# A change to a kernel

A Trainium2 kernel in Tile for eight cores. Each change is traced through the code before it is run; then its result is given, and at the end why.

## The inputs

From the reference program:

~~~python
kernel_name = 'mk_adj_ffn_d2_adj_256_33987d'
~~~

The reference program's inputs, by name, type and shape, before any split over the cores:

~~~text
x: bfloat16 [64, 256, 256]
adj: bfloat16 [64, 256, 256]
L0_gnn_theta: bfloat16 [256, 256]
L0_gnn_W_h: bfloat16 [256, 256]
L0_gnn_W_t: bfloat16 [256, 256]
L0_gnn_b_t: bfloat16 [256]
L0_ffn_W_ih: bfloat16 [1024, 256]
L0_ffn_W_hh: bfloat16 [1024, 256]
L0_ffn_b_ih: bfloat16 [1024]
L0_ffn_b_hh: bfloat16 [1024]
L0_ffn_W_lin: bfloat16 [2, 256]
L0_ffn_b_lin: bfloat16 [2]
L0_ffn_fw_att: bfloat16 [1, 256]
L0_ffn_bw_att: bfloat16 [1, 256]
L1_gnn_W: bfloat16 [256, 256]
L1_gnn_b: bfloat16 [256]
L1_ffn_Wt: bfloat16 [1024, 256]
L1_ffn_bt: bfloat16 [1024]
L1_ffn_sl_cvx: bfloat16 [1024, 8]
L1_ffn_of_cvx: bfloat16 [1024, 8]
L1_ffn_sl_ccv: bfloat16 [1024, 8]
L1_ffn_of_ccv: bfloat16 [1024, 8]
L1_ffn_alpha: bfloat16 [1024]
L1_ffn_Wc: bfloat16 [256, 1024]
L1_ffn_bc: bfloat16 [1024]
L1_ffn_Wg: bfloat16 [256, 1024]
L1_ffn_bg: bfloat16 [1024]
L1_ffn_Wd: bfloat16 [1024, 256]
L1_ffn_bd: bfloat16 [256]
~~~

## The kernel

This version passes the check below. Parts that the changes do not touch are left out, as marked.

~~~python
import concourse.bass as bass
import concourse.tile as tile
from concourse import mybir
from concourse.masks import make_identity
BF = mybir.dt.bfloat16
F32 = mybir.dt.float32
AF = mybir.ActivationFunctionType
OP = mybir.AluOpType
AX = mybir.AxisListType
PSUM = bass.MemoryType.PSUM
DRAM = bass.MemoryType.DRAM
NB = 8
N = 256
T = NB * N
NT = T // 512
HC = 1024
BIG = 1.0e30
def input_shard_spec():
    ax = ("core_a", "core_b", "hbm")
    return {"x": (ax, None, None), "adj": (ax, None, None)}
def kernel(tc, ins, outs):
    nc = tc.nc
    out = outs[0]
    V, S, PE, G, SY = nc.vector, nc.scalar, nc.tensor, nc.gpsimd, nc.sync
    with tc.tile_pool(name="keep", bufs=1) as keep, tc.tile_pool(
        name="dram", bufs=1, space=DRAM
    ) as dram:
        ident = keep.tile([128, 128], BF, name="ident")
        make_identity(nc, ident[:])
        ones = keep.tile([128, 128], BF, name="ones")
        V.memset(ones[:], 1.0)
        n256 = keep.tile([128, 128], BF, name="n256")
        V.memset(n256[:], -1.0 / 256.0)
        c256 = keep.tile([128, 1], BF, name="c256")
        V.memset(c256[:], 1.0 / 256.0)
        mhalf = keep.tile([128, 16], F32, name="mhalf")
        V.memset(mhalf[:], -0.5)
        nident = keep.tile([128, 128], BF, name="nident")
        V.tensor_scalar(nident[:], ident[:], -1.0, None, OP.mult)
        cdiag = keep.tile([128, 128], BF, name="cdiag")
        V.tensor_tensor(cdiag[:], ident[:], n256[:], OP.add)
        dsel = keep.tile([128, 129], BF, name="dsel")
        V.memset(dsel[:], 0.0)
        V.tensor_copy(dsel[:, 0:128], ident[:])
        V.tensor_tensor(dsel[:, 1:129], dsel[:, 1:129], ident[:], OP.subtract)
        dselq = keep.tile([128, 33], BF, name="dselq")
        for j in range(4):
            V.tensor_copy(dselq[32 * j:32 * j + 32, :], dsel[32 * j:32 * j + 32, 32 * j:32 * j + 33])
        for j in range(1, 4):
            V.tensor_copy(dselq[32 * j:32 * j + 32, 0:1], ident[32 * j:32 * j + 32, 32 * j:32 * j + 1])
        xnT = keep.tile([128, 2, T], BF, name="xnT")
        cst = keep.tile([128, 8], F32, name="cst")
        ap_ = keep.tile([128, 8, 16], F32, name="ap_")
        lo_ = keep.tile([128, 8, 16], F32, name="lo_")
        hi_ = keep.tile([128, 8, 16], F32, name="hi_")
        wd = keep.tile([128, 8, 128], F32, name="wd")
        w2f = keep.tile([128, 8, 128], F32, name="w2f")
        wb = keep.tile([128, 3, 256], F32, name="wb")
        w0 = keep.tile([128, 8], F32, name="w0")
        def colload(pool, name, nm, k, eng=None):
            raw = pool.tile([128, k], BF, name=nm + "_r")
            with nc.allow_non_contiguous_dma(reason="small vector"):
                (eng or G).dma_start(raw[:], ins[name].rearrange("(k p) -> p k", p=128))
            t = pool.tile([128, k], F32, name=nm)
            V.tensor_copy(t[:], raw[:])
            return t
        def rsqrt(dst, src):
            G.tensor_tensor(dst, src, mhalf[:, 0:src.shape[-1]], OP.pow)
        with tc.tile_pool(name="res", bufs=1) as res:
            xT = res.tile([128, 2, T], F32, name="xT")
            adjT = res.tile([128, NB, 2, N], BF, name="adjT")
            disB = res.tile([128, T], BF, name="disB")
            discol = res.tile([128, 16], F32, name="discol")
            W1c = res.tile([128, 2, 256], BF, name="W1c")
            b1tb = res.tile([128, 2, NB], F32, name="b1tb")
            tb = res.tile([128, 2, NB], F32, name="tb")
            with tc.tile_pool(name="lw", bufs=1) as lw, tc.tile_pool(name="pw", bufs=3) as aw:
                wihT = lw.tile([128, 2, 1024], BF, name="wihT")
                whhT = lw.tile([128, 2, 1024], BF, name="whhT")
                brow = lw.tile([2, 1024], BF, name="brow")
                xnat = lw.tile([128, 16, 256], BF, name="xnat")
                anat = lw.tile([128, 16, 256], BF, name="anat")
                Fa = lw.tile([128, 16, 256], BF, name="Fa")
                xr = ins["x"].rearrange("b (h p) d -> p (b h) d", p=128)
                ar = ins["adj"].rearrange("b (h p) d -> p (b h) d", p=128)
                for i in range(4):
                    SY.dma_start(xnat[:, 4 * i:4 * i + 4, :], xr[:, 4 * i:4 * i + 4, :])
                for i in range(4):
                    S.dma_start(anat[:, 4 * i:4 * i + 4, :], ar[:, 4 * i:4 * i + 4, :])
                Wcat = lw.tile([128, 2, 3, 256], BF, name="Wcat")
                for q, nm in enumerate(("theta", "W_h", "W_t")):
                    SY.dma_start(Wcat[:, :, q, :], ins["L0_gnn_" + nm].rearrange("(k p) e -> p k e", p=128))
                btr = lw.tile([1, 256], BF, name="btr")
                SY.dma_start(btr[:], ins["L0_gnn_b_t"][:].unsqueeze(0))
                raws = []
                for nm in ("W_ih", "W_hh"):
                    raw = lw.tile([128, 8, 256], BF, name="raw" + nm)
                    SY.dma_start(raw[:], ins["L0_ffn_" + nm].rearrange("(g p) d -> p g d", p=128))
                    raws.append(raw)
                SY.dma_start(brow[0:1, :], ins["L0_ffn_b_ih"][:].unsqueeze(0))
                SY.dma_start(brow[1:2, :], ins["L0_ffn_b_hh"][:].unsqueeze(0))
                W1 = lw.tile([128, 2, 256], BF, name="W1")
                SY.dma_start(W1[:], ins["L1_gnn_W"].rearrange("(k p) e -> p k e", p=128))
                ncol = lw.tile([128, 16], F32, name="ncol")
                mv = lw.tile([128, 2, 16, 2], F32, name="mv")
                rs = lw.tile([128, 2, 16], F32, name="rs")
                def transpose2(dst, src, tps, eng):
                    tp = tps.tile([128, 2, 256], BF, name="tp")
                    for h in range(2):
                        for k in range(2):
                            PE.transpose(tp[:, k, h * 128:(h + 1) * 128], src(h, k), ident[:])
                    if eng is S:
                        S.activation(dst, tp[:], AF.Copy)
                    else:
                        eng.tensor_copy(dst, tp[:])
                def ln_nat(src, tiles, xout):
                    n = len(tiles)
                    st = aw.tile([128, n, 6], F32, name="st")
                    vt = aw.tile([128, n], F32, name="vt")
                    rt = aw.tile([128, n], F32, name="rt")
                    mt = aw.tile([128, n, 2], F32, name="mt")
                    for a, i in enumerate(tiles):
                        yield "V", 0.34
                        V.bn_stats(st[:, a, :], src[:, i, :])
                    for a, i in enumerate(tiles):
                        yield "V", 0.08
                        V.bn_aggr(mt[:, a, :], st[:, a, :])
                    yield "V", 0.07
                    V.tensor_scalar(vt[:], mt[:, :, 1], 1e-5, None, OP.add)
                    yield "G", 1.0
                    rsqrt(rt[:], vt[:])
                    xn = aw.tile([128, n, 256], BF, name="xn")
                    for a, i in enumerate(tiles):
                        yield "V", 0.26
                        V.tensor_scalar(xn[:, a, :], src[:, i, :], mt[:, a, 0:1], rt[:, a:a + 1], OP.subtract, OP.mult)
                    xout.append(xn)
                def gnn0(h, wk, batch):
                    todo = []
                    def fin(pb, u, ex):
                        yield "V", 0.2
                        V.tensor_scalar(ex, ex, -1.0, None, OP.add)
                        yield "V", 0.34
                        V.tensor_tensor(u, u, ex, OP.max)
                        xv_ = xnat[:].rearrange("p (b h) d -> p h b d", h=2)[:, h, 2 * pb:2 * pb + 2, :]
                        yield "V", 0.34
                        V.tensor_tensor(xv_, xv_, u.rearrange("p (b d) -> p b d", b=2), OP.add)
                    if batch:
                        ua = lw.tile([128, 4, 512], BF, name="ua")
                        ea = lw.tile([128, 4, 512], BF, name="ea")
                    for pb in range(4):
                        pt = {}
                        for nm, q in (("het", 1), ("gt", 2)):
                            ps = wk.tile([128, 2, 256], F32, name="wk")
                            first = True
                            for bb in range(2):
                                i = 2 * (2 * pb + bb) + h
                                for k in range(2):
                                    yield "P", 0.11
                                    PE.matmul(ps[:, bb, :], xnT[:, k, i * 128:(i + 1) * 128], Wcat[:, k, q, :], start=first, stop=(q == 1 and k == 1), skip_group_check=True)
                                    first = False
                                if q == 2:
                                    yield "P", 0.11
                                    PE.matmul(ps[:, bb, :], ones[0:1, :], btr[:], start=False, stop=True, skip_group_check=True)
                            dst = aw.tile([128, 512], BF, name=nm)
                            yield "A", 0.57
                            S.activation(dst[:], ps[:].rearrange("p b d -> p (b d)"), AF.Copy if q == 1 else AF.Tanh, scale=1.0 if q == 1 else 0.5)
                            pt[nm] = dst
                        het, gate = pt["het"], pt["gt"]
                        ps = wk.tile([128, 2, 256], F32, name="wk")
                        first = True
                        for bb in range(2):
                            b = 2 * pb + bb
                            for j in range(2):
                                yield "P", 0.11
                                PE.matmul(ps[:, bb, :], adjT[:, b, j, h * 128:(h + 1) * 128], Fa[:, 2 * b + j, :], start=first, stop=(j == 1), skip_group_check=True)
                                first = False
                        if batch:
                            u, ex = ua[:, pb, :], ea[:, pb, :]
                        else:
                            u = aw.tile([128, 512], BF, name="u")[:]
                            ex = aw.tile([128, 512], BF, name="ex")[:]
                        yield "V", 0.2
                        V.tensor_scalar(gate[:], gate[:], 0.5, 0.5, OP.mult, OP.add)
                        for bb in range(2):
                            i = 2 * (2 * pb + bb) + h
                            yield "V", 0.33
                            V.scalar_tensor_tensor(u[:, bb * 256:(bb + 1) * 256], ps[:, bb, :], ncol[:, i:i + 1], het[:, bb * 256:(bb + 1) * 256], OP.mult, OP.subtract)
                        yield "V", 0.34
                        V.tensor_tensor(u, u, gate[:], OP.mult)
# ... lines 190 to 192 left out
                        V.tensor_scalar(ex, u, 0.0, None, OP.min)
                        if batch:
                            todo.append((pb, u, ex))
                        else:
                            yield "A", 0.57
                            S.activation(ex, ex, AF.Exp)
                            yield from fin(pb, u, ex)
                            yield from ln1(h, pb, wk)
                    if batch:
                        yield "A", 1.9
                        S.activation(ea[:], ea[:], AF.Exp)
                        for a in todo:
                            yield from fin(*a)
                            yield from ln1(h, a[0], wk)
                def ln1(h, pb, wk):
                    xo = []
                    yield from ln_nat(xnat, [2 * (2 * pb + bb) + h for bb in range(2)], xo)
                    tp = wk.tile([128, 2, 256], BF, name="wk")
                    for bb in range(2):
                        for k in range(2):
                            yield "P", 0.1
                            PE.transpose(tp[:, k, bb * 128:(bb + 1) * 128], xo[0][:, bb, k * 128:(k + 1) * 128], ident[:])
                    dst = x1nT[:].rearrange("p k (b h t) -> p k h b t", h=2, b=NB)[:, :, h, 2 * pb:2 * pb + 2, :]
                    if h:
                        for k in range(2):
                            yield "V", 0.34
                            V.tensor_copy(dst[:, k], tp[:, k].rearrange("p (b t) -> p b t", b=2))
                    else:
                        yield "A", 0.57
                        S.activation(dst, tp[:].rearrange("p k (b t) -> p k b t", b=2), AF.Copy)
                def run(gen):
                    for _ in gen:
                        pass
                x1nT = lw.tile([128, 2, T], BF, name="x1nT")
                with tc.tile_pool(name="aps", bufs=2, space=PSUM) as tps, tc.tile_pool(name="awk", bufs=6, space=PSUM) as wk:
                    acol = lw.tile([128, 16], F32, name="acol")
                    for q in range(4):
                        xo = []
                        run(ln_nat(xnat, list(range(4 * q, 4 * q + 4)), xo))
                        xn = xo[0]
                        for i in range(2):
                            a = 4 * q + 2 * i
                            transpose2(xnT[:, :, a * 128:(a + 2) * 128], lambda h, k: xn[:, 2 * i + h, k * 128:(k + 1) * 128], tps, S)
                    for b in range(NB):
                        for h in range(2):
                            junk = aw.tile([128, 256], BF, name="junk")
                            S.activation(junk[:], anat[:, 2 * b + h, :], AF.Abs, accum_out=acol[:, 2 * b + h:2 * b + h + 1])
                        tp = tps.tile([128, 2, 256], BF, name="tp")
                        for h in range(2):
                            for j in range(2):
                                PE.transpose(tp[:, j, h * 128:(h + 1) * 128], anat[:, 2 * b + h, j * 128:(j + 1) * 128], ident[:])
                        V.tensor_copy(adjT[:, b], tp[:])
                        if b % 4 == 3:
                            sl = slice(2 * b - 6, 2 * b + 2)
                            V.tensor_scalar(acol[:, sl], acol[:, sl], 1e-6, None, OP.add)
                            rsqrt(ncol[:, sl], acol[:, sl])
                    for raw, dst in zip(raws, (wihT, whhT)):
                        for g2 in range(4):
                            transpose2(dst[:, :, g2 * 256:(g2 + 1) * 256], lambda h, k: raw[:, 2 * g2 + h, k * 128:(k + 1) * 128], tps, V if g2 % 2 else S)
                    for i in range(16):
                        ps = wk.tile([128, 256], F32, name="wk")
                        for k in range(2):
                            PE.matmul(ps[:], xnT[:, k, i * 128:(i + 1) * 128], Wcat[:, k, 0, :], start=(k == 0), stop=(k == 1))
                        S.activation(Fa[:, i, :], ps[:], AF.Copy, scale=ncol[:, i:i + 1])
                    run(gnn0(0, wk, False))
                hs = lw.tile([128, N, 2, NB], BF, name="hs")
                with tc.tile_pool(name="lps", bufs=2, space=PSUM) as lps, tc.tile_pool(
                    name="lwk", bufs=1, space=PSUM
                ) as wk, tc.tile_pool(name="lcp", bufs=1, space=PSUM) as lcp, tc.tile_pool(
                    name="lt", bufs=3
                ) as lt, tc.tile_pool(name="c", bufs=1) as pc, tc.tile_pool(name="cw", bufs=2) as cw:
                    xv = x1nT[:].rearrange("p k (b t) -> p k t b", b=NB)
                    SG = 16
                    cc2 = lcp.tile([128, 2, 16, 2], F32, name="cc2")
                    V.memset(cc2[:], 0.0)
                    d0 = [pc.tile([128, 16, 2], F32, name=f"d0_{i}") for i in range(2)]
                    d1 = [pc.tile([128, 16, 2], F32, name=f"d1_{i}") for i in range(2)]
                    for i in range(2):
                        V.memset(d0[i][:], 0.0)
                    def row2(nm):
                        r = pc.tile([128, 2], BF, name=nm + "r")
                        with nc.allow_non_contiguous_dma(reason="small vector"):
                            SY.dma_start(r[:], ins["L0_ffn_" + nm].rearrange("o (k p) -> p (o k)", p=128))
                        return r
                    fwr, bwr = row2("fw_att"), row2("bw_att")
                    wl = pc.tile([128, 2, 2], BF, name="wl")
                    with nc.allow_non_contiguous_dma(reason="small matrix"):
                        for k in range(2):
                            SY.dma_start(wl[:, k, :], ins["L0_ffn_W_lin"][:, k * 128:(k + 1) * 128].rearrange("l p -> p l"))
                    bl = pc.tile([128, 2], BF, name="bl")
                    SY.dma_start(bl[:], ins["L0_ffn_b_lin"][:].unsqueeze(0).broadcast_to([128, 2]))
                    b1r = pc.tile([128, 2], BF, name="b1r")
                    with nc.allow_non_contiguous_dma(reason="small vector"):
                        SY.dma_start(b1r[:], ins["L1_gnn_b"].rearrange("(k p) -> p k", p=128))
                    wtb = pc.tile([128, 8, 256], BF, name="wtb")
                    SY.dma_start(wtb[:], ins["L1_ffn_Wt"].rearrange("(g p) d -> p g d", p=128))
                    cols = {}
                    for nm in ("alpha", "bt"):
                        cols[nm] = pc.tile([128, 8], BF, name=nm + "_r")
                        with nc.allow_non_contiguous_dma(reason="small vector"):
                            SY.dma_start(cols[nm][:], ins["L1_ffn_" + nm].rearrange("(k p) -> p k", p=128))
                    slof = {}
                    for nm in ("cvx", "ccv"):
                        for pre in ("sl_", "of_"):
                            slof[pre + nm] = pc.tile([128, 8, 8], BF, name="r" + pre + nm)
                            SY.dma_start(slof[pre + nm][:], ins["L1_ffn_" + pre + nm].rearrange("(g p) e -> p g e", p=128))
                    def residual():
                        for b in range(NB):
                            tp = wk.tile([128, 2, 256], BF, name="wk")
                            for h in range(2):
                                for k in range(2):
                                    yield "P", 0.1
                                    PE.transpose(tp[:, k, h * 128:(h + 1) * 128], xnat[:, 2 * b + h, k * 128:(k + 1) * 128], ident[:])
                            for k in range(2):
                                yield "V", 0.34
                                V.tensor_copy(xT[:, k, b * 256:(b + 1) * 256], tp[:, k])
                    def gnn1_consts():
                        cp = wk.tile([128, 16], F32, name="wk")
# ... lines 311 to 317 left out
                        dgc = pc.tile([128, 16], F32, name="dgc")
                        zc = pc.tile([128, 16], F32, name="zc")
# ... lines 320 to 330 left out
                        for j in range(NT):
                            ps = wk.tile([128, 512], F32, name="wk")
                            dgm = cw.tile([128, 4, 128], BF, name="dgm")
# ... lines 334 to 342 left out
                        ps = wk.tile([128, 2, 256], F32, name="wk")
# ... lines 344 to 352 left out
                    fw = pc.tile([128, 2], F32, name="fw")
                    bw = pc.tile([128, 2], F32, name="bw")
                    fb = pc.tile([128, 2], F32, name="fb")
                    nfw = pc.tile([128, 2], F32, name="nfw")
                    bd1 = pc.tile([128, 1], F32, name="bd1")
                    b1 = pc.tile([128, 2], F32, name="b1")
                    CTS = (64, 64, 64, 32, 16, 16)
                    scm = {}
                    for CT in sorted(set(CTS)):
                        scm[CT] = pc.tile([128, NB, CT], BF, name=f"scm{CT}")
# ... lines 363 to 378 left out
                    def mix(t1, CT):
# ... lines 380 to 383 left out
                        ps = wk.tile([128, n], F32, name="wk")
# ... lines 385 to 390 left out
                        mask = cw.tile([128, CT, NB], BF, name="mask")
                        yield "V", 0.07 + n * 0.001
                        V.tensor_scalar(mask[:].rearrange("p t b -> p (t b)"), ps[:], bd1[:, 0:1], 0.0, OP.add, OP.is_gt)
                        for k in range(2):
                            w = cw.tile([128, NB, CT], F32, name=f"w{k}")
# ... lines 396 to 400 left out
                            m2 = cw.tile([128, CT, NB], BF, name=f"m2{k}")
                            yield "V", 0.2
                            V.tensor_scalar(m2[:], mask[:], nfw[:, k:k + 1], 2.0, OP.mult, OP.add)
                            m3 = cw.tile([128, NB, CT], F32, name=f"m3{k}")
                            yield en, n * 0.002
                            E.tensor_tensor(m3[:].rearrange("p b t -> p t b"), m2[:], hs[:, tsl, k, :], OP.mult)
                            inc = cw.tile([128, NB, CT], F32, name=f"inc{k}")
# ... lines 408 to 415 left out
                    def hull():
# ... lines 417 to 426 left out
                        bt = pc.tile([128, 8], F32, name="bt")
                        yield "V", 0.1
                        V.tensor_copy(bt[:], cols["bt"][:])
                        sp = pc.tile([128, 2, 8], F32, name="sp")
# ... lines 431 to 433 left out
                        jlt = pc.tile([128, 8, 8], F32, name="jlt")
# ... lines 435 to 438 left out
                        k0 = pc.tile([128, 2, 8], F32, name="k0")
                        for q, nm in ((0, "cvx"), (1, "ccv")):
                            ab = []
                            for pre in ("sl_", "of_"):
                                d_ = pc.tile([128, 8, 8], F32, name="s" + pre + nm)
# ... lines 444 to 447 left out
                            tmp = pc.tile([128, 8, 8], F32, name="tmpl")
# ... lines 449 to 453 left out
                            dead = pc.tile([128, 8, 8], F32, name="dead")
                            M = 4
                            for g in range(0, 8, M):
                                gs = slice(g, g + M)
                                def t64(nm_):
                                    return pc.tile([128, M, 8, 8], F32, name=nm_)
# ... lines 460 to 506 left out
                            rb = pc.tile([128, 8, 8], BF, name="rb")
# ... lines 508 to 511 left out
                            live = pc.tile([128, 8, 8], F32, name="live")
# ... lines 513 to 519 left out
                        c0 = pc.tile([128, 8, 16], F32, name="c0")
# ... lines 521 to 530 left out
                        def __init__(self, gens):
                            self.gens = list(gens)
                            self.cur = None
                            self.pend = None
                        def peek(self, t):
                            while self.pend is None:
                                if self.cur is None:
                                    k = next((i for i, (r, _) in enumerate(self.gens) if r <= t), None)
                                    if k is None:
                                        return None
                                    self.cur = self.gens.pop(k)[1]
                                self.pend = next(self.cur, None)
                                if self.pend is None:
                                    self.cur = None
                            return self.pend
# ... lines 546 to 563 left out
                        def drain(self, t):
                            while self.unit(t, 1e9) is not None:
                                pass
                    def xproj(t0, banks):
                        banks["fo"] = lps.tile([128, 2, SG, 16], F32, name="pfo")
                        banks["g"] = lps.tile([128, SG, 16], F32, name="pg")
                        banks["i"] = lps.tile([128, SG, 16], F32, name="pi")
# ... lines 571 to 581 left out
                    def flat(ap):
                        return ap.rearrange("p a b -> p (a b)")
# ... lines 584 to 592 left out
                    ET = mybir.EngineType
                    with tc.manual_schedule(engines={ET.PE, ET.Activation, ET.DVE}):
# ... lines 595 to 598 left out
                        for t in range(N):
# ... lines 600 to 611 left out
                            def rec(ps, gts):
                                if t == 0:
                                    return
                                for gi, g in enumerate(gts):
                                    gs = slice(g * 128, (g + 1) * 128)
                                    for k in range(2):
                                        PE.matmul(ps[:, gi * 8:(gi + 1) * 8], whhT[:, k, gs], hs[:, t - 1, k, :], start=False, stop=(k == 1), skip_group_check=True)
                            rec(pfo[:, 0, s_], (2, 3))
                            sf = lt.tile([128, 16], F32, name="sf")
# ... lines 621 to 626 left out
                            so = lt.tile([128, 16], F32, name="so")
# ... lines 628 to 630 left out
                            th = lt.tile([128, 16], F32, name="lth")
                            S.activation(th[:], cur[:, :, 1], AF.Tanh)
                            V.tensor_tensor(hs[:, t].rearrange("p k b -> p (k b)"), so[:], th[:], OP.mult)
                            if nxg is not None:
                                for _ in range(2):
                                    next(nxg, None)
                            if t + 1 < N:
                                e = early.unit(t, 0.5)
                                if e is None:
                                    e = main.unit(t, 0.5)
                                if e != "V":
# ... lines 642 to 645 left out
                    for k in range(2):
                        V.tensor_scalar(tb[:, k, :], carry[k], bw[:, k:k + 1], None, OP.mult)
                        V.tensor_scalar(b1tb[:, k, :], tb[:, k, :], b1[:, k:k + 1], None, OP.add)
            x3 = keep.tile([128, 2, T], BF, name="x3")
            xdr = dram.tile([128, 2, T], BF, name="xdr")
            XQ = keep.tile([128, 8, 512], BF, name="XQ")
            with tc.tile_pool(name="ew", bufs=2) as ew, tc.tile_pool(name="eps", bufs=1, space=PSUM) as eps:
                def center_sq(src, var):
                    ce = eps.tile([128, 2, 512], F32, name="ce", bufs=2)
                    for k in range(2):
                        for q in range(2):
                            PE.matmul(ce[:, k, :], (cdiag if q == k else n256)[:], src[:, q, :], start=(q == 0), stop=(q == 1))
                    sq = ew.tile([128, 2, 512], BF, name="sq")
                    S.activation(sq[:], ce[:], AF.Square)
                    vp = eps.tile([128, 4], F32, name="vp")
                    for i in range(4):
                        for k in range(2):
                            PE.matmul(vp[:, i:i + 1], sq[:, k, i * 128:(i + 1) * 128], c256[:], start=(i == 0 and k == 0), stop=(k == 1), skip_group_check=True)
                    V.tensor_scalar(var, vp[:], 1e-5, None, OP.add)
                    return ce
                for j in range(NT):
                    js = slice(j * 512, (j + 1) * 512)
                    xb = ew.tile([128, 2, 512], BF, name="xb")
                    for k in range(2):
                        for bb in range(2):
                            b = 2 * j + bb
                            V.tensor_scalar(xb[:, k, bb * 256:(bb + 1) * 256], xT[:, k, b * 256:(b + 1) * 256], tb[:, k, b:b + 1], None, OP.add)
                    vt = ew.tile([128, 4], F32, name="vt")
                    center_sq(xb[:], vt[:])
                    sc = ew.tile([128, 4], F32, name="sc")
                    rsqrt(sc[:], vt[:])
                    G.tensor_tensor(sc[:], sc[:], discol[:, 4 * j:4 * j + 4], OP.mult)
                    F = ew.tile([128, 4, 256], BF, name="F")
                    for i in range(4):
                        if i % 2 == 0:
                            ps = eps.tile([128, 2, 256], F32, name="Fp")
                        for k in range(2):
                            PE.matmul(ps[:, i % 2, :], xb[:, k, i * 128:(i + 1) * 128], W1c[:, k, :], start=(i % 2 == 0 and k == 0), stop=(k == 1), skip_group_check=True)
                        S.activation(F[:, i, :], ps[:, i % 2, :], AF.Copy, scale=sc[:, i:i + 1])
                    for e in range(2):
                        es = slice(e * 128, (e + 1) * 128)
                        ps = eps.tile([128, 512], F32, name="ag")
                        first = True
                        for bb in range(2):
                            for m in range(2):
                                PE.matmul(ps[:, bb * 256:(bb + 1) * 256], F[:, 2 * bb + m, es], adjT[:, 2 * j + bb, m, :], start=first, stop=False, skip_group_check=True)
                                first = False
                            for m in range(2):
                                PE.matmul(ps[:, bb * 256 + m * 128:bb * 256 + (m + 1) * 128], F[:, 2 * bb + m, es], ident[:], start=False, stop=(m == 1), skip_group_check=True)
                        u = ew.tile([128, 512], F32, name="u")
                        V.tensor_tensor(u[:], ps[:], disB[:, js], OP.mult)
                        for bb in range(2):
                            b = 2 * j + bb
                            V.scalar_tensor_tensor(x3[:, e, b * 256:(b + 1) * 256], u[:, bb * 256:(bb + 1) * 256], b1tb[:, e, b:b + 1], xT[:, e, b * 256:(b + 1) * 256], OP.add, OP.add)
                    vt = ew.tile([128, 4], F32, name="vt")
                    ce = center_sq(x3[:, :, js], vt[:])
                    rc = ew.tile([128, 4], F32, name="rc")
                    rsqrt(rc[:], vt[:])
                    ps = eps.tile([128, 512], F32, name="rp")
                    for i in range(4):
                        dgm = ew.tile([128, 128], BF, name="dgm")
                        V.tensor_scalar(dgm[:], ident[:], rc[:, i:i + 1], None, OP.mult)
                        PE.matmul(ps[:, i * 128:(i + 1) * 128], ones[:], dgm[:], start=(i == 0), stop=True, skip_group_check=True)
                    rsb = ew.tile([128, 512], BF, name="rsb")
                    S.activation(rsb[:], ps[:], AF.Copy)
                    V.tensor_tensor(xnT[:, :, js], ce[:], rsb[:].unsqueeze(1).broadcast_to([128, 2, 512]), OP.mult)
                    dlt = ew.tile([128, 512], BF, name="dlt")
                    V.tensor_tensor(dlt[:], xnT[:, 1, js], xnT[:, 0, js], OP.subtract)
                    SY.dma_start(xdr[:, 0, js], dlt[:])
                    SY.dma_start(xdr[:, 1, js], xnT[:, 0, js])
                    for k in range(2):
                        for q in range(4):
                            (SY if k else G).dma_start(XQ[32 * j:32 * j + 32, 4 * k + q, :], xnT[32 * q:32 * q + 32, k, js])
        with tc.tile_pool(name="f", bufs=1) as pf:
            TT = pf.tile([128, 8, T], BF, name="TT")
            TF = TT[:].rearrange("p g t -> p (g t)")
            with tc.tile_pool(name="xb", bufs=3) as pxb, tc.tile_pool(
                name="y", bufs=3
            ) as py, tc.tile_pool(name="r", bufs=3) as pr:
                OFS = 2 * T + HC
                dve_tiles = [(2, HC)] + [(g, 0) for g in range(3, 8)]
                def dve_pair(p):
                    xd = pxb.tile([128, 2, T], BF, name="xd")
                    SY.dma_start(xd[:], xdr[p:p + 1, :, :].broadcast_to([128, 2, T]))
                    if p == 0:
                        yb, ya, yc = TF[:, OFS:4 * T], TF[:, 4 * T:6 * T], TF[:, 6 * T:8 * T]
                    else:
                        yb = py.tile([128, 2 * T - HC], BF, name="yb")[:]
                        ya = py.tile([128, 2 * T], BF, name="ya")[:]
                        yc = py.tile([128, 2 * T], BF, name="yc")[:]
                    xX = xd[:, 1, :]
                    for dst, c0_, tiles in ((yc, 0, ((6, 0, T), (7, 0, T))), (ya, 0, ((4, 0, T), (5, 0, T))), (yb, 0, ((2, HC, T), (3, 0, T)))):
                        o = 0
                        for g, a0, a1 in tiles:
                            V.tensor_scalar(dst[:, o:o + a1 - a0], xd[:, 0, a0:a1], wd[:, g, p:p + 1], w2f[:, g, p:p + 1], OP.max, OP.add)
                            o += a1 - a0
                    G.dma_start(ya.rearrange("p (a t) -> p a t", a=2), xdr[p:p + 1, 1, :].unsqueeze(1).broadcast_to([128, 2, T]), accum_op=OP.add)
                    G.dma_start(yb[:, 0:T - HC], xdr[p:p + 1, 1, HC:T].broadcast_to([128, T - HC]), accum_op=OP.add)
                    G.dma_start(yb[:, T - HC:], xdr[p:p + 1, 1, :].broadcast_to([128, T]), accum_op=OP.add)
                    ycv = yc.rearrange("p (a t) -> p a t", a=2)
                    G.tensor_tensor(ycv, ycv, xX.unsqueeze(1).broadcast_to([128, 2, T]), OP.add)
                    return yb, ya, yc
                def dve_max(ys):
                    yb, ya, yc = ys
                    for y, c0_, c1_ in ((ya, 4 * T, 6 * T), (yb, OFS, 4 * T), (yc, 6 * T, 8 * T)):
                        V.tensor_tensor(TF[:, c0_:c1_], TF[:, c0_:c1_], y, OP.max)
                def dve_stream():
                    lag = []
                    for p in range(128):
                        ys = dve_pair(p)
                        if p:
                            lag.append(ys)
                        if len(lag) > 2:
                            dve_max(lag.pop(0))
                        yield
                    for ys in lag:
                        dve_max(ys)
                def act_stream(tps):
                    regs = [tps.tile([128, T], F32, name=f"reg{g}") for g in range(2)]
                    def xq1(g, blk, c, first):
                        for j in range(4):
                            js = slice(32 * j, 32 * j + 32)
                            PE.matmul(regs[g][:, j * 512:(j + 1) * 512], dselq[js, c:c + 1].broadcast_to([32, 128]), XQ[js, blk, :], start=first, stop=False, skip_group_check=True, tile_position=(32 * j, 0))
                    def upd(g, d):
                        if d % 32 == 0:
                            xq1(g, d // 32 - 1, 32, False)
                            if d < 256:
                                xq1(g, d // 32, 0, False)
                        else:
                            xq1(g, d // 32, d % 32, d == 1)
                    for g in range(2):
                        upd(g, 1)
                    for d in range(1, 256):
                        for g in range(2):
                            r = pr.tile([128, T], BF, name="rr")
# ... lines 781 to 788 left out
                def act_stream2(tps):
                    regs = [tps.tile([128, 512], F32, name=f"rh{q}") for q in range(HC // 512)]
                    def upd(q, d):
                        qs = slice(q * 512, (q + 1) * 512)
                        if d % 128 == 0:
                            PE.matmul(regs[q][:], dsel[:, 128:129].broadcast_to([128, 128]), xnT[:, d // 128 - 1, qs], start=False, stop=False, skip_group_check=True)
                            if d < 256:
                                PE.matmul(regs[q][:], dsel[:, 0:1].broadcast_to([128, 128]), xnT[:, d // 128, qs], start=False, stop=False, skip_group_check=True)
                        else:
                            PE.matmul(regs[q][:], dsel[:, d % 128:d % 128 + 1].broadcast_to([128, 128]), xnT[:, d // 128, qs], start=(d == 1), stop=False, skip_group_check=True)
                    for q in range(HC // 512):
                        upd(q, 1)
                    for d in range(1, 256):
                        for q in range(HC // 512):
                            r = pr.tile([128, 512], BF, name="rr2")
# ... lines 804 to 811 left out
                def step(gen):
                    return next(gen, "end") != "end"
                with tc.tile_pool(name="tps", bufs=1, space=PSUM) as tps:
# ... lines 815 to 821 left out
                with tc.tile_pool(name="tps2", bufs=1, space=PSUM) as tps2:
# ... lines 823 to 827 left out
            with tc.tile_pool(name="g", bufs=1) as pg, tc.tile_pool(
                name="gw", bufs=2
            ) as gw, tc.tile_pool(name="gps", bufs=2, space=PSUM) as gps:
                Wc = pg.tile([128, 2, 1024], BF, name="Wc")
                SY.dma_start(Wc[:], ins["L1_ffn_Wc"].rearrange("(k p) e -> p k e", p=128))
                Wg = pg.tile([128, 2, 1024], BF, name="Wg")
                SY.dma_start(Wg[:], ins["L1_ffn_Wg"].rearrange("(k p) e -> p k e", p=128))
                Wd = pg.tile([128, 8, 256], BF, name="Wd")
# ... lines 836 to 839 left out
                bd = pg.tile([1, 256], BF, name="bd")
                SY.dma_start(bd[:], ins["L1_ffn_bd"][:].unsqueeze(0))
                dg = pg.tile([128, 8, 16, 128], BF, name="dg")
                H = 1024
                for h in range(2):
                    hsl = slice(h * H, (h + 1) * H)
                    fus = pg.tile([128, 8, H], BF, name="fus", bufs=2)
                    for g in range(8):
                        cl = gw.tile([128, H], BF, name="cl")
                        gt = gw.tile([128, H], BF, name="gt")
                        for W, bb, dst, fn, sc in ((Wc, bc, cl, AF.Gelu, 1.0), (Wg, bg, gt, AF.Tanh, 0.5)):
                            for q in range(2):
                                ps = gps.tile([128, 512], F32, name="fps")
# ... lines 853 to 856 left out
                        acc = gps.tile([128, H], F32, name="acc")
                        for e in range(16):
                            if h == 0:
                                S.activation(dg[:, g, e, :], ident[:], AF.Copy, scale=ap_[:, g, e:e + 1])
                            cz = gw.tile([128, H], BF, name="cz", bufs=4)
# ... lines 862 to 864 left out
                        tr = gw.tile([128, H], BF, name="tr")
# ... lines 866 to 869 left out
                    for hh in range(2):
                        ob = pg.tile([128, 4, 256], BF, name="ob", bufs=2)
                        for i in range(4):
                            o = hh * 512 + i * 128
                            ps = gps.tile([128, 256], F32, name="ops", bufs=2)
# ... lines 875 to 880 left out
                        every = dram.tile([128, 8, 1024], BF, name="every", bufs=4)
# ... lines 882 to 891 left out
~~~

## The check

Each version is built for the chip and then run in the instruction-level simulator with its race detector on. The run must end, and the outputs must be finite and agree with the reference within bounds. A version can fail by a data race, a semaphore race, a deadlock, NaN or inf, wrong values, a read of memory that it has not written, or a refusal by the build. The simulator fills memory that was never written with NaN and refuses most reads of bytes that still belong to an earlier tile. Tile gives a tile its slot at its first write; tiles of one tag take their slots in the order in which the code first writes them, while other ready work may be reordered; a deadlock over slots is found when the kernel is built. The race detector takes semaphore waits and drains, with what follows from them, as order. Queue order serves between TensorE's matmuls and transposes, except in the row-tile case below; on another engine it does not order a compute instruction's write after an earlier compute instruction's read, whatever the distance. It also counts as data races, when nothing orders them, two engines on one PSUM bank and 32-partition quadrant, reads included; two matmuls from different row tiles of one tiling mode into one bank and quadrant; and two Pool instructions in which different Q7 cores both read or both write the same 16 partitions, the cores being counted from each operand's start partition. A wait on an engine's compute instruction covers its earlier compute instructions. Most reads of SBUF or PSUM bytes last written under another tensor's name are refused, padding included.

## Change 1, to the kernel above

~~~diff
--- before.py
+++ after.py
@@ -74,12 +74,14 @@
             W1c = res.tile([128, 2, 256], BF, name="W1c")
             b1tb = res.tile([128, 2, NB], F32, name="b1tb")
             tb = res.tile([128, 2, NB], F32, name="tb")
-            with tc.tile_pool(name="lw", bufs=1) as lw, tc.tile_pool(name="pw", bufs=3) as aw:
+            with tc.tile_pool(name="lw", bufs=1) as lw, tc.tile_pool(name="pw", bufs=4) as aw:
                 wihT = lw.tile([128, 2, 1024], BF, name="wihT")
                 whhT = lw.tile([128, 2, 1024], BF, name="whhT")
                 brow = lw.tile([2, 1024], BF, name="brow")
                 xnat = lw.tile([128, 16, 256], BF, name="xnat")
-                anat = lw.tile([128, 16, 256], BF, name="anat")
+                rwc = tc.tile_pool(name="rw", bufs=1)
+                rw = rwc.__enter__()
+                anat = rw.tile([128, 16, 256], BF, name="anat")
                 Fa = lw.tile([128, 16, 256], BF, name="Fa")
                 xr = ins["x"].rearrange("b (h p) d -> p (b h) d", p=128)
                 ar = ins["adj"].rearrange("b (h p) d -> p (b h) d", p=128)
@@ -94,7 +96,7 @@
                 SY.dma_start(btr[:], ins["L0_gnn_b_t"][:].unsqueeze(0))
                 raws = []
                 for nm in ("W_ih", "W_hh"):
-                    raw = lw.tile([128, 8, 256], BF, name="raw" + nm)
+                    raw = rw.tile([128, 8, 256], BF, name="raw" + nm)
                     SY.dma_start(raw[:], ins["L0_ffn_" + nm].rearrange("(g p) d -> p g d", p=128))
                     raws.append(raw)
                 SY.dma_start(brow[0:1, :], ins["L0_ffn_b_ih"][:].unsqueeze(0))
@@ -147,7 +149,7 @@
                     if batch:
                         ua = lw.tile([128, 4, 512], BF, name="ua")
                         ea = lw.tile([128, 4, 512], BF, name="ea")
-                    for pb in range(4):
+                    def part(pb):
                         pt = {}
                         for nm, q in (("het", 1), ("gt", 2)):
                             ps = wk.tile([128, 2, 256], F32, name="wk")
@@ -198,6 +200,15 @@
                             S.activation(ex, ex, AF.Exp)
                             yield from fin(pb, u, ex)
                             yield from ln1(h, pb, wk)
+                    if not batch:
+                        parts = [part(pb) for pb in range(4)]
+                        while parts:
+                            for g_ in list(parts):
+                                if next(g_, None) is None:
+                                    parts.remove(g_)
+                        return
+                    for pb in range(4):
+                        yield from part(pb)
                     if batch:
                         yield "A", 1.9
                         S.activation(ea[:], ea[:], AF.Exp)
@@ -255,6 +266,7 @@
                             PE.matmul(ps[:], xnT[:, k, i * 128:(i + 1) * 128], Wcat[:, k, 0, :], start=(k == 0), stop=(k == 1))
                         S.activation(Fa[:, i, :], ps[:], AF.Copy, scale=ncol[:, i:i + 1])
                     run(gnn0(0, wk, False))
+                rwc.__exit__(None, None, None)
                 hs = lw.tile([128, N, 2, NB], BF, name="hs")
                 with tc.tile_pool(name="lps", bufs=2, space=PSUM) as lps, tc.tile_pool(
                     name="lwk", bufs=1, space=PSUM
@@ -649,42 +661,47 @@
             x3 = keep.tile([128, 2, T], BF, name="x3")
             xdr = dram.tile([128, 2, T], BF, name="xdr")
             XQ = keep.tile([128, 8, 512], BF, name="XQ")
-            with tc.tile_pool(name="ew", bufs=2) as ew, tc.tile_pool(name="eps", bufs=1, space=PSUM) as eps:
-                def center_sq(src, var):
-                    ce = eps.tile([128, 2, 512], F32, name="ce", bufs=2)
+            with tc.tile_pool(name="ew", bufs=3) as ew, tc.tile_pool(name="eps", bufs=1, space=PSUM) as eps:
+                def center_sq(src, var, tag):
+                    ce = eps.tile([128, 2, 512], F32, name=tag)
                     for k in range(2):
                         for q in range(2):
                             PE.matmul(ce[:, k, :], (cdiag if q == k else n256)[:], src[:, q, :], start=(q == 0), stop=(q == 1))
                     sq = ew.tile([128, 2, 512], BF, name="sq")
                     S.activation(sq[:], ce[:], AF.Square)
-                    vp = eps.tile([128, 4], F32, name="vp")
+                    vp = eps.tile([128, 4], F32, name="sm", bufs=2)
                     for i in range(4):
                         for k in range(2):
                             PE.matmul(vp[:, i:i + 1], sq[:, k, i * 128:(i + 1) * 128], c256[:], start=(i == 0 and k == 0), stop=(k == 1), skip_group_check=True)
                     V.tensor_scalar(var, vp[:], 1e-5, None, OP.add)
                     return ce
-                for j in range(NT):
-                    js = slice(j * 512, (j + 1) * 512)
-                    xb = ew.tile([128, 2, 512], BF, name="xb")
-                    for k in range(2):
-                        for bb in range(2):
+                st_ = [{} for _ in range(NT)]
+                def stage_a(j):
+                    d = st_[j]
+                    xb = d["xb"] = ew.tile([128, 2, 512], BF, name="xb")
+                    for bb in range(2):
+                        for k in range(2):
                             b = 2 * j + bb
-                            V.tensor_scalar(xb[:, k, bb * 256:(bb + 1) * 256], xT[:, k, b * 256:(b + 1) * 256], tb[:, k, b:b + 1], None, OP.add)
+                            S.activation(xb[:, k, bb * 256:(bb + 1) * 256], xT[:, k, b * 256:(b + 1) * 256], AF.Identity, bias=tb[:, k, b:b + 1], scale=1.0)
                     vt = ew.tile([128, 4], F32, name="vt")
-                    center_sq(xb[:], vt[:])
-                    sc = ew.tile([128, 4], F32, name="sc")
+                    center_sq(xb[:], vt[:], "ca")
+                    sc = d["sc"] = ew.tile([128, 4], F32, name="sc")
                     rsqrt(sc[:], vt[:])
                     G.tensor_tensor(sc[:], sc[:], discol[:, 4 * j:4 * j + 4], OP.mult)
+                def stage_b(j):
+                    d = st_[j]
+                    js = slice(j * 512, (j + 1) * 512)
+                    xb, sc = d["xb"], d["sc"]
                     F = ew.tile([128, 4, 256], BF, name="F")
                     for i in range(4):
                         if i % 2 == 0:
-                            ps = eps.tile([128, 2, 256], F32, name="Fp")
+                            ps = eps.tile([128, 2, 256], F32, name="wk", bufs=2)
                         for k in range(2):
                             PE.matmul(ps[:, i % 2, :], xb[:, k, i * 128:(i + 1) * 128], W1c[:, k, :], start=(i % 2 == 0 and k == 0), stop=(k == 1), skip_group_check=True)
                         S.activation(F[:, i, :], ps[:, i % 2, :], AF.Copy, scale=sc[:, i:i + 1])
                     for e in range(2):
                         es = slice(e * 128, (e + 1) * 128)
-                        ps = eps.tile([128, 512], F32, name="ag")
+                        ps = eps.tile([128, 512], F32, name="wk", bufs=2)
                         first = True
                         for bb in range(2):
                             for m in range(2):
@@ -697,18 +714,24 @@
                         for bb in range(2):
                             b = 2 * j + bb
                             V.scalar_tensor_tensor(x3[:, e, b * 256:(b + 1) * 256], u[:, bb * 256:(bb + 1) * 256], b1tb[:, e, b:b + 1], xT[:, e, b * 256:(b + 1) * 256], OP.add, OP.add)
+                def stage_c(j):
+                    d = st_[j]
+                    js = slice(j * 512, (j + 1) * 512)
                     vt = ew.tile([128, 4], F32, name="vt")
-                    ce = center_sq(x3[:, :, js], vt[:])
-                    rc = ew.tile([128, 4], F32, name="rc")
+                    d["ce"] = center_sq(x3[:, :, js], vt[:], "cc")
+                    rc = d["rc"] = ew.tile([128, 4], F32, name="rc")
                     rsqrt(rc[:], vt[:])
-                    ps = eps.tile([128, 512], F32, name="rp")
+                def stage_d(j):
+                    d = st_[j]
+                    js = slice(j * 512, (j + 1) * 512)
+                    ps = eps.tile([128, 512], F32, name="sm", bufs=2)
                     for i in range(4):
-                        dgm = ew.tile([128, 128], BF, name="dgm")
-                        V.tensor_scalar(dgm[:], ident[:], rc[:, i:i + 1], None, OP.mult)
+                        dgm = ew.tile([128, 128], BF, name="dgm", bufs=4)
+                        V.tensor_scalar(dgm[:], ident[:], d["rc"][:, i:i + 1], None, OP.mult)
                         PE.matmul(ps[:, i * 128:(i + 1) * 128], ones[:], dgm[:], start=(i == 0), stop=True, skip_group_check=True)
                     rsb = ew.tile([128, 512], BF, name="rsb")
                     S.activation(rsb[:], ps[:], AF.Copy)
-                    V.tensor_tensor(xnT[:, :, js], ce[:], rsb[:].unsqueeze(1).broadcast_to([128, 2, 512]), OP.mult)
+                    V.tensor_tensor(xnT[:, :, js], d["ce"][:], rsb[:].unsqueeze(1).broadcast_to([128, 2, 512]), OP.mult)
                     dlt = ew.tile([128, 512], BF, name="dlt")
                     V.tensor_tensor(dlt[:], xnT[:, 1, js], xnT[:, 0, js], OP.subtract)
                     SY.dma_start(xdr[:, 0, js], dlt[:])
@@ -716,6 +739,10 @@
                     for k in range(2):
                         for q in range(4):
                             (SY if k else G).dma_start(XQ[32 * j:32 * j + 32, 4 * k + q, :], xnT[32 * q:32 * q + 32, k, js])
+                for i in range(NT + 3):
+                    for k, f in enumerate((stage_a, stage_b, stage_c, stage_d)):
+                        if 0 <= i - k < NT:
+                            f(i - k)
         with tc.tile_pool(name="f", bufs=1) as pf:
             TT = pf.tile([128, 8, T], BF, name="TT")
             TF = TT[:].rearrange("p g t -> p (g t)")
~~~

### Trace

**Step 1. Hunks in order.**
- `pw` goes from `bufs=3` to `bufs=4`. This covers tags `st`, `vt`, `rt`, `mt`, `xn`, `het`, `gt`, `u`, `ex`, `junk`.
- A new pool `rw` is opened by hand. `anat` (8192 B per partition) moves from `lw` to `rw`.
- `rawW_ih` and `rawW_hh` (4096 B each) move to `rw`.
- The body of the `gnn0` loop becomes a generator `part(pb)`. With `batch` false, four parts are run in round robin; with `batch` true, they run one after another.
- `rw` is closed after the `aps`/`awk` block and before `hs`.
- `ew` goes to 3 slots. `center_sq` takes a `tag`: PSUM tags `ca` and `cc` (one slot each) replace `ce` (two slots), and `vp` becomes tag `sm` with 2 slots.
- The loop over `j` is cut into `stage_a` to `stage_d`. The bias add moves to ScalarE. `Fp` and `ag` share tag `wk` with 2 slots, and `rp` joins tag `sm`. `dgm` gets 4 slots.
- A driver loop runs the stages skewed over `i`.

**Step 2. Round robin and its tags.** Does lockstep need more slots than exist? All four parts have the same yields for h = 0. On a trip, each part writes one `het`, later one `gt`, one `u`, one `ex`, then one each of `st`, `vt`, `rt`, `mt`, `xn`. Four live tiles per tag meet four slots. PSUM tag `wk` in `awk` has six: the four `het` banks are filled and then read by four `S.activation`. The `gt` tiles of parts 0 and 1 take slots five and six, and part 2 takes a bank freed by a `het` read that comes earlier in code order. The `agg` and `tp` tiles follow the same way: every release is earlier in the code than the write that needs it. Each part opens its own bank with `start=first`, so no group's clear reaches another's bits. Closed. Lines 190 to 192 are left out and are not guessed at.

**Step 3. Names inside `part`.** `u`, `ex`, `ps`, `pt`, `het`, `gate` are locals of each generator. `todo`, `ua`, `ea` come from the enclosing scope. For `batch`, `todo` is filled by `yield from part(pb)` for pb = 0..3 before `ea` is exponentiated, as needed. `xnat` rows are `2*(2*pb+bb)+h`, disjoint across parts. Closed by those indices.

**Step 4. The `rw` pool.** Do reads of its tiles outlive it? In the printed lines, `anat` is read by the `AF.Abs` activation and `PE.transpose`, and `raws` by `transpose2`, all inside the `aps` block. The close comes after that block, so the nesting is last in, first out. The bodies of `gnn1_consts` are partly left out; the printed part shows no read of `anat`. The space left by 16384 B outweighs the extra `pw` slot: 2048 for `xn`, 4·1024, 512, and small ones, near 6.8 KiB. Closed on what is printed.

**Step 5. PSUM total in the last phase.** `ca` is [128, 2, 512] fp32 = 4 KiB = 2 banks; `cc` 2 banks; `sm` 2 × 1 bank; `wk` 2 × 1 bank. That is 8. The Trainium skill's PSUM page gives 8 banks of 2 KiB per partition, and the earlier PSUM pools have closed. It fits exactly.

**Step 6. The new ScalarE add.** `S.activation(xb…, AF.Identity, bias=tb[:, k, b:b + 1], scale=1.0)` takes fp32 SBUF in, bf16 SBUF out, and a [128, 1] bias. The Trainium skill's ScalarE page allows per-partition pointer operands. `tb` is written in the `tb[:, k, :]` loop before. Legal.

**Step 7. The driver, run by hand.** NT = 2048 // 512 = 4, so `for i in range(NT + 3)` gives i = 0..6.
- i = 0: a(0).
- i = 1: a(1), b(0).
- i = 2: a(2), b(1), c(0).
- i = 3: a(3), b(2), c(1), d(0).
- i = 6: d(3).

At every `i` the tuple `(stage_a, stage_b, stage_c, stage_d)` puts c(i−2) before d(i−3).

**Step 8. Tag `ca`.** a(j) writes it, `S.activation(sq[:], ce[:], AF.Square)` reads it, and the returned tile is not used again. One slot suffices; a(j+1) waits only for that Square.

**Step 9. Tag `cc`.** c(0) writes `cc` at i = 2 and keeps it in `d["ce"]`. Its last read is `V.tensor_tensor(xnT[:, :, js], d["ce"][:], rsb[:]…)` in d(0) at i = 3. Before that line, c(1) writes a new `cc` with only one slot. Can the scheduler advance d(0) ahead of c(1)? Other ready work may be reordered, so the blocked matmul does not itself settle this; the tags inside d(0) decide.

**Step 10. What d(0) needs.** The `V.tensor_tensor` needs `rsb`. `rsb` comes from `S.activation(rsb[:], ps[:], AF.Copy)`, where `ps = eps.tile([128, 512], F32, name="sm", bufs=2)`. The order of first writes on `sm` in the code is: vp a(0), vp a(1), vp a(2), vp c(0), vp a(3), vp c(1), then `ps` of d(0). Tiles of one tag are first written in code order, so `ps` of d(0) follows vp of c(1).

**Step 11. What vp of c(1) needs.** Its matmuls read `sq` of c(1), which is the Square of `ce` of c(1), which needs the `cc` slot. That slot is released only after d(0)'s `V.tensor_tensor`. The chain is: `cc`(1) ← read of `cc`(0) in d(0) ← `rsb`(0) ← `sm` of d(0) ← `sm` of c(1) ← `sq`(1) ← `cc`(1). It closes on itself. Does a second `sm` slot break it? No: the order, not the number of slots, holds `ps` of d(0) back.

**Step 12. Remaining tags.** `xb` and `sc` live from a(j) to b(j) with 3 slots; `rc` lives from c(j) to d(j) with 3. Tag `wk` in `stage_b` is written and read within the stage, two banks in turn. `dgm` is read by the matmul of the same trip. None adds another fault.

**Step 13. Weighing.** The round robin, the `rw` pool and the bank total hold. The one fault is the cycle between the single `cc` slot and the write order of `sm`, met at i = 3. It depends on no timing, and waits over slots are resolved when the kernel is built. The forecast is a deadlock found by the build, before any simulated value.

Verdict before the run: it deadlocks (chance of passing: 5 in 100).

### Result

The version deadlocked.

~~~text
concourse.bass_interp.DeadlockException: Deadlock detected!
Tile cc_9129 (needed by I-9130, InstMatmult from kernel.py::669) is waiting for a slot of tag 'cc' (without tag= or offset=, a tile's tag is its name) of pool 'eps' (bufs=1); all of that tag's slots are held by cc_9042.
If the tiles on a line above must be live at the same time, raise bufs= for their tag or give some of them another tag.
Core 0, ins I-9131, InstMatmult from kernel.py::669 deadlocked waiting for instruction I-9130, InstMatmult from kernel.py::669 to start in instruction I-9131
Core 0, ins I-9132, InstMatmult from kernel.py::669 deadlocked waiting for instruction I-9131, InstMatmult from kernel.py::669 to start in instruction I-9132
Core 0, ins I-9135, InstActivation from kernel.py::671 deadlocked waiting for instruction I-9131, InstMatmult from kernel.py::669 to complete in instruction I-9135
Core 0, ins I-9135, InstActivation from kernel.py::671 deadlocked waiting for instruction I-9133, InstMatmult from kernel.py::669 to complete in instruction I-9135
Core 0, ins I-9137, InstMatmult from kernel.py::675 deadlocked waiting for instruction I-9135, InstActivation from kernel.py::671 to complete in instruction I-9137
Core 0, ins I-9138, InstMatmult from kernel.py::675 deadlocked waiting for instruction I-9135, InstActivation from kernel.py::671 to complete in instruction I-9138
Core 0, ins I-9138, InstMatmult from kernel.py::675 deadlocked waiting for instruction I-9137, InstMatmult from kernel.py::675 to start in instruction I-9138
Core 0, ins I-9139, InstMatmult from kernel.py::675 deadlocked waiting for instruction I-9135, InstActiv
~~~

## Trying a fix

Steps 9 to 11 found this. `cc_9042` is c(0)'s tile and `cc_9129` is c(1)'s, blocked at I-9130; the printed message is cut. A repair must place d(0)'s read before c(1)'s first write. A second `cc` slot would need ten banks, so the stage order is changed.

~~~diff
--- before.py
+++ after.py
@@ -741,5 +741,5 @@
                             (SY if k else G).dma_start(XQ[32 * j:32 * j + 32, 4 * k + q, :], xnT[32 * q:32 * q + 32, k, js])
                 for i in range(NT + 3):
-                    for k, f in enumerate((stage_a, stage_b, stage_c, stage_d)):
+                    for k, f in ((0, stage_a), (1, stage_b), (3, stage_d), (2, stage_c)):
                         if 0 <= i - k < NT:
                             f(i - k)
~~~

At i = 3 the order becomes a(3), b(2), d(0), c(1). The `sm` tile of d(0) now precedes the one of c(1), and `cc` is read for the last time before it is rewritten. d(j) still follows c(j) by one trip, and PSUM stays at eight banks. The risk is a fault that the deadlock hid, in the round robin, the `rw` pool or the SBUF total; the printed lines show none. Chance of passing: 88 in 100.

The patched version passed the check.

The run confirms that writing `stage_d` ahead of `stage_c` on each trip removes the deadlock, and that no fault in the round robin, the `rw` pool or the space total stops the check; the patched version was not run on a chip. The patch cures the fault. The try's "must" is too strict if it means code order: two one-slot tags for `vp` and for `ps` of `stage_d` would also keep eight banks and cut the chain at `sm`; that was not run. The patch moves the `cc` read and the `sm` write together, and the printed message stops before `ps` of `stage_d(0)`, so that link rests on the order rule and the printed code. All four stages stay skewed and no hunk is taken back; `stage_c(j+1)` still waits for the one `cc` slot that `stage_d(j)` reads.

## Why change 1 failed

The rule that decides the case is Tile's order for tags, given with the check: tiles of one tag are first written in the order in which the code writes them. It ties `ps` of `stage_d(0)` to the earlier `vp` of `stage_c(1)` once both share `sm`.

Before the change, `ce` had two slots, `vp` and `rp` were separate tags, and each `j` was written through to its last read of `ce` before the next `j` began.

On a chip. The build stops while the instructions are being ordered, so no program exists and nothing reaches a chip.

The trace in hindsight. The forecast was right, by the right cause. Steps 9 to 11 decided it, and the `sm` order in step 10 recounts correctly.

Step 4 is false in "near 6.8 KiB": 2048 + 4·1024 + 512 + 192 is 6848 B, about 6.7 KiB. Its "outweighs" also misses that `rw` is still open in the `aps` block, so its 16384 B are not yet free there.

Step 2 noted that lines 190 to 192 are left out, and step 4 that `gnn1_consts` is partly hidden. The pass of the patched version settles the doubts over space, the round robin and the eight PSUM banks in this check. No second fault showed.

To carry over. When a loop is skewed into stages, check each one-slot tile kept across stages: either write its last reader before the next trip's first write of that tag, or make sure that neither the reader nor anything it needs waits on that write in any way, for instance through another shared tag's write order.
